# A change to a kernel

A Trainium2 kernel in raw Bass. Each change is traced through the code before it is run; then its result is given, and at the end why.

## The inputs

From the reference program:

~~~python
kernel_name = 'mk_adaln_ffn_d1_seqx_r8_f71a4a'
_drawn_inputs = setup_inputs
def setup_inputs(seed: int=0):
    np.random.seed(seed)
    _w = jnp.asarray
    def _rec_inputs():
        import jax
        import jax.numpy as jnp
        _rk = jax.random.key(seed)
        x = -8.015e-05 + 0.9999 * jax.random.normal(jax.random.fold_in(_rk, 1), (128, 32, 256), jnp.float32)
        _lenS = 32 - jax.random.randint(jax.random.fold_in(_rk, 7), (128,), 0, max(1, 32 // 4) + 1, jnp.int32)
        _lenS2 = 32 - jax.random.randint(jax.random.fold_in(_rk, 8), (128,), 0, max(1, 32 // 4) + 1, jnp.int32)
        cond_1024 = 0.00191187 + 0.999416 * jax.random.normal(jax.random.fold_in(_rk, 11), (128, 128), jnp.float32)
        return (x, cond_1024)
    x, cond_1024 = _rec_inputs()
    def _L0_cond_setup():
        import jax, jax.numpy as jnp
        import numpy as np
        B, N, V_DIM, Q_DIM = (32, 100, 256, 128)
        key = jax.random.key(seed)
        k1, k2, k3, k4 = jax.random.split(key, 4)
        v = jax.random.normal(k1, (B, N, V_DIM), dtype=jnp.float32)
        q = jax.random.normal(k2, (B, Q_DIM), dtype=jnp.float32)
        W3 = jax.random.normal(k3, (Q_DIM, V_DIM), dtype=jnp.float32) * (1.0 / np.sqrt(Q_DIM))
        b3 = jnp.zeros((V_DIM,), dtype=jnp.float32)
        W2 = jax.random.normal(k4, (V_DIM, V_DIM), dtype=jnp.float32) * (1.0 / np.sqrt(V_DIM))
        b2 = jnp.zeros((V_DIM,), dtype=jnp.float32)
        return {'v': v, 'q': q, 'W3': W3, 'b3': b3, 'W2': W2, 'b2': b2}
    _L0_cond_all = _L0_cond_setup()
    _L0_cond_in = {k: v for k, v in _L0_cond_all.items() if k in ('W3', 'b3', 'W2', 'b2')}
    del _L0_cond_all
    def _L0_ffn_setup():
        import jax, jax.numpy as jnp
        import numpy as np
        D_MODEL = 256
        HIDDEN = int(2 * D_MODEL * 4 / 3)
        def ternary_quant(w):
            s = jnp.mean(jnp.abs(w))
            q = jnp.clip(jnp.round(w / s), -1.0, 1.0) * s
            return w + jax.lax.stop_gradient(q - w)
        key = jax.random.key(seed)
        k0, k1, k2, k3 = jax.random.split(key, 4)
        x = jax.random.normal(k0, (4, 512, D_MODEL), dtype=jnp.float32)
        std_in = 1.0 / np.sqrt(D_MODEL)
        std_h = 1.0 / np.sqrt(HIDDEN)
        w1 = jax.random.uniform(k1, (HIDDEN, D_MODEL), jnp.float32, -std_in, std_in)
        w3 = jax.random.uniform(k2, (HIDDEN, D_MODEL), jnp.float32, -std_in, std_in)
        w2 = jax.random.uniform(k3, (D_MODEL, HIDDEN), jnp.float32, -std_h, std_h)
        return {'x': x, 'w1': w1, 'w3': w3, 'w2': w2}
    _L0_ffn_all = _L0_ffn_setup()
    _L0_ffn_in = {k: v for k, v in _L0_ffn_all.items() if k in ('w1', 'w3', 'w2')}
    del _L0_ffn_all
    return {'x': x, 'cond_1024': cond_1024, 'L0_cond_W3': _L0_cond_in['W3'], 'L0_cond_b3': _L0_cond_in['b3'], 'L0_cond_W2': _L0_cond_in['W2'], 'L0_cond_b2': _L0_cond_in['b2'], 'L0_ffn_w1': _L0_ffn_in['w1'], 'L0_ffn_w3': _L0_ffn_in['w3'], 'L0_ffn_w2': _L0_ffn_in['w2']}
def setup_inputs(seed=0):
    import zlib
    import numpy as np
    out = dict(_drawn_inputs(seed))
    spreads = {'L0_cond_b3': (0.0, 0.1), 'L0_cond_b2': (0.0, 0.8)}
    factors = {}
    for name, (base, spread) in spreads.items():
        noise = np.random.default_rng([zlib.crc32(name.encode()), seed]).standard_normal(out[name].shape)
        drawn = base * np.exp(spread * noise) if base else spread * noise
        out[name] = jnp.asarray(drawn.astype(out[name].dtype))
    for name, factor in factors.items():
        out[name] = (out[name] * factor).astype(out[name].dtype)
    return out
~~~

## The kernel

This version passes the check below.

~~~python
from contextlib import ExitStack
import concourse.bass as bass
from concourse import mybir
F32 = mybir.dt.float32
F32R = mybir.dt.float32r
BF16 = mybir.dt.bfloat16
ALU = mybir.AluOpType
ACT = mybir.ActivationFunctionType
AX = mybir.AxisListType
P = 128
WARM_UP = 5
BANK = 512
def adaln_ternary_ffn_kernel(nc, x, cond, W3, b3, W2, b2, w1, w3, w2, out):
    B, S, D = x.shape
    Q = cond.shape[1]
    H = w1.shape[0]
    DC = D // P
    HC = H // P
    HR = H - HC * P
    HR2 = 64
    RM = HR2 + HR
    W2_HALF = (HC + 1) // 2
    STEPS = HC + 1
    PARTS = [range(0, 2), range(2, STEPS)]
    LOADED = STEPS // 2
    GT = BANK
    NG = B * S // GT
    TT = GT // P
    HALVES = 2
    NH = NG * HALVES
    HT = GT // HALVES
    HB = HT // S
    HTT = TT // HALVES
    AHEAD = 2
    EARLY = AHEAD * HALVES
    SUMMED = (1, 2)
    NCT = 4
    SUM_AT = range(STEPS + 2, (NG - 1) * STEPS, STEPS)
    FIRST_OUT = 5
    TURNED = range(NG - 1)
    NC = 4
    BT = 32
    QB = P // BT
    QF = HALVES * HB
    HTB = HT // BT
    W_COUNT = float(H * D)
    assert B == P and Q == P and HR <= HR2 and RM <= P and NG == 8 and HT % S == 0 and DC == 2 and STEPS == 6 and EARLY == 4 and S == BT and len(SUM_AT) == NG - AHEAD
    x_v = x.rearrange("b s d -> (b s) d").rearrange("(g t p) d -> g p t d", t=TT, p=P)
    x_b = x.rearrange("b s d -> (b s) d").rearrange("(n b t) (c q e) -> n q t c b e", b=HTB, t=BT, c=DC, e=BT)
    out_b = out.rearrange("b s d -> (b s) d").rearrange("(g b t) (c q e) -> g q t c b e", b=GT // BT, t=BT, c=DC, e=BT)
    out_v = out.rearrange("b s d -> (b s) d").rearrange("(g t p) d -> g p t d", t=TT, p=P)
    with ExitStack() as ctx:
        def sb(name, shape, dt):
            return ctx.enter_context(nc.sbuf_tensor(name, shape, dt))
        def sem(name):
            return ctx.enter_context(nc.semaphore(name))
        cond_sb = sb("cond_sb", [P, Q], F32)
        b_rows = sb("b_rows", [2 * DC, P], F32)
        condT = sb("condT", [P, B], F32)
        b_cols = sb("b_cols", [P, 2 * DC], F32)
        b3_col = [b_cols[:, c:c + 1] for c in range(DC)]
        b2_col = [b_cols[:, DC + c:DC + c + 1] for c in range(DC)]
        W3_sb = sb("W3_sb", [P, D], F32)
        W2_sb = sb("W2_sb", [P, DC, D], F32)
        qT = sb("qT", [P, NH, DC, HB], F32)
        w1_sb = sb("w1_sb", [P, STEPS, D], F32)
        w3_sb = sb("w3_sb", [P, STEPS, D], F32)
        w2_sb = sb("w2_sb", [P, DC, H], F32)
        w1_t = sb("w1_t", [P, STEPS, D], BF16)
        w3_t = sb("w3_t", [P, STEPS, D], BF16)
        w2_t = sb("w2_t", [P, DC, H], BF16)
        abs_sums = sb("abs_sums", [P, 3, 2], F32)
        scales = sb("scales", [P, 3], F32)
        limits = sb("limits", [P, 3], F32)
        inverse = sb("inverse", [P, 3], F32)
        checked = sb("checked", [P, 3], F32)
        out_scale = sb("out_scale", [P, 1], F32)
        T13 = sb("T13", [P, DC, 2 * HC * P + 2 * HR2], F32R)
        T2 = sb("T2", [P, STEPS, D], F32R)
        ident = sb("ident", [P, P], F32)
        ident16 = sb("ident16", [P, P], BF16)
        ones = sb("ones", [P, P], F32)
        mix = sb("mix", [P, P], F32)
        warm = sb("warm", [P, 1], F32)
        xo = sb("xo", [P, AHEAD + 1, TT, D], F32)
        sizes = [sb(f"size{k}", [P, n], F32) for k, n in enumerate((STEPS * D, STEPS * D, DC * H))]
        xb = sb("xb", [P, NH, DC, HT], F32)
        turned = sb("turned", [P, 2, DC, GT], F32)
        xT = sb("xT", [P, 2, DC, HT], F32)
        vsum = sb("vsum", [P, 2, DC * HB], F32)
        y = sb("y", [P, 2, DC, HT], F32)
        x1 = sb("x1", [P, 2, DC, HT], F32)
        ct = sb("ct", [P, NCT, DC, HT], F32)
        c_hi = sb("c_hi", [P, NC, DC, GT], F32R)
        c_lo = sb("c_lo", [P, NC, DC, GT], F32R)
        silu = sb("silu", [P, 2, GT], F32)
        gf = sb("gf", [P, 3, GT], F32)
        g_hi = [sb(f"g_hi{j}", [P, GT], F32R) for j in range(HC)]
        g_lo = [sb(f"g_lo{j}", [P, GT], F32R) for j in range(HC)]
        g_rest = sb("g_rest", [P, GT], F32R)
        bank = ctx.enter_context(nc.psum_tensor("bank", [P, 8, BANK], F32))
        h1 = [bank[:, 2 * s, :] for s in range(2)]
        h3 = [bank[:, 2 * s + 1, :] for s in range(2)]
        o = [bank[:, 4 + b, :].rearrange("p (t d) -> p t d", t=2) for b in range(TT // 2)]
        o_turned = [bank[:, 4 + c, :] for c in range(DC)]
        o_last = bank[:, 6, 0:D]
        condT_ps = bank[:, 4, 0:B]
        b_cols_ps = bank[:, 3, 0:2 * DC]
        q_first_ps = bank[:, 5, 0:DC * QF].rearrange("p (c b) -> p c b", c=DC)
        q_rest_ps = bank[:, 4, 0:DC * (B - QF)].rearrange("p (c b) -> p c b", c=DC)
        sums_ps = [bank[:, b, 0:2] for b in (4, 5, 7)]
        w13_ps = [[bank[:, 2 + k + 2 * part, :].bitcast(BF16)[:, 0:DC * len(PARTS[part]) * P]
                   .rearrange("p (c n) -> p c n", c=DC) for part in range(2)] for k in range(2)]
        w2_ps = [bank[:, 4 + b, :].bitcast(BF16) for b in range(2)]
        def mixed_of(n):
            return bank[:, (6, 0, 2, 0)[n], :]
        def z_of(n):
            b = (7, 1, 7, 6)[n] if n < EARLY else (7, 6)[n % 2]
            return bank[:, b, :].rearrange("p (c n) -> p c n", c=DC)
        got_cond, got_W3, got_b = sem("got_cond"), sem("got_W3"), sem("got_b")
        got_W2 = [sem(f"got_W2_{k}") for k in range(DC)]
        got_w1, got_w3 = [[sem(f"got_w{k}_{part}") for part in range(2)] for k in (1, 3)]
        got_w2 = sem("got_w2")
        got_first = [sem(f"got_first{t}") for t in range(HTT)]
        got_half = [sem(f"got_half{n}") for n in range(1, EARLY)]
        got_blocks = [sem(f"got_blocks{n}") for n in range(NH)]
        got_group = sem("got_group")
        stored = sem("stored")
        turned_stored = [sem(f"turned_stored{s}") for s in range(2)]
        added = sem("added")
        const_ready = sem("const_ready")
        zeroed = sem("zeroed")
        mix_ready = sem("mix_ready")
        first_part_done = sem("first_part_done")
        condT_done, condT_copied = sem("condT_done"), sem("condT_copied")
        b_cols_done, b_cols_copied = sem("b_cols_done"), sem("b_cols_copied")
        q_done, q_ready, q_rest_ready = sem("q_done"), sem("q_ready"), sem("q_rest_ready")
        abs_done, sums_done, limit_done = sem("abs_done"), sem("sums_done"), sem("limit_done")
        scale_step = sem("scale_step")
        first_abs_done = sem("first_abs_done")
        ternary_done = [sem(f"ternary_done{k}") for k in range(3)]
        checked_done = sem("checked_done")
        first_hi_done, early_hi_done, early_lo_done = sem("first_hi_done"), sem("early_hi_done"), sem("early_lo_done")
        wT_done = sem("wT_done")
        part_done = [sem("w1_part_done"), sem("w3_part_done")]
        T1_copied, T3_copied, T2_copied = sem("T1_copied"), sem("T3_copied"), sem("T2_copied")
        mixed_done, xT_done, vsum_done, y_done, x1_done = sem("mixed_done"), sem("xT_done"), sem("vsum_done"), sem("y_done"), sem("x1_done")
        z_done, relu_done, c_hi_done, c_lo_done = sem("z_done"), sem("relu_done"), sem("c_hi_done"), sem("c_lo_done")
        h1_done, h3_done = sem("h1_done"), sem("h3_done")
        silu_done, g_done, g_hi_done, g_lo_done = sem("silu_done"), sem("g_done"), sem("g_hi_done"), sem("g_lo_done")
        o_done = [sem(f"o_done{b}") for b in range(2)]
        o_free = [sem(f"o_free{b}") for b in range(2)]
        block = ctx.enter_context(nc.Block())
        def by_batch(ap):
            return ap.rearrange("p (b s) -> p b s", s=S)
        def flat(ap):
            return ap.rearrange("p c n -> p (c n)")
        def over_sequence(ap):
            return ap.unsqueeze(2).broadcast_to([P, DC * HB, S])
        def half_of(tensor, n):
            return tensor[:, n // HALVES % NC, :, n % HALVES * HT:(n % HALVES + 1) * HT]
        def kept(g):
            return xo[:, min(g, AHEAD)]
        def rows_of(j):
            return slice(0, P) if j < HC else slice(0, HR)
        def summed_at(m):
            return (SUM_AT.index(m) + AHEAD) * HALVES if m in SUM_AT else None
        @block.sync
        def _(sp):
            for free in o_free:
                sp.sem_inc(free, 1)
            def load_half(n):
                g, h = n // HALVES, n % HALVES
                sp.dma_start(kept(g)[:, h * HTT:(h + 1) * HTT], x_v[g, :, h * HTT:(h + 1) * HTT]).then_inc(got_half[n - 1], 16)
            def load_w13(w_sb, w, got, between=None):
                cut = LOADED * P
                sp.dma_start(w_sb[:, 0:LOADED, :], w[0:cut, :].rearrange("(j p) d -> p j d", p=P)).then_inc(got[0], 16)
                if between is not None:
                    load_half(between)
                sp.dma_start(w_sb[:, LOADED:HC, :], w[cut:HC * P, :].rearrange("(j p) d -> p j d", p=P)).then_inc(got[1], 16)
                sp.dma_start(w_sb[0:HR, HC, :], w[HC * P:H, :]).then_inc(got[1], 16)
            sp.dma_start(kept(0)[:, 0], x_v[0, :, 0]).then_inc(got_first[0], 16)
            sp.dma_start(W3_sb[:], W3).then_inc(got_W3, 16)
            sp.dma_start(kept(0)[:, 1], x_v[0, :, 1]).then_inc(got_first[1], 16)
            load_half(1)
            for k in range(DC):
                sp.dma_start(W2_sb[:, k], W2[k * P:(k + 1) * P, :]).then_inc(got_W2[k], 16)
            load_half(2)
            sp.wait_ge(zeroed, 2)
            load_w13(w1_sb, w1, got_w1, between=3)
            load_w13(w3_sb, w3, got_w3)
            sp.dma_start(w2_sb[:], w2.rearrange("(c p) h -> p c h", p=P)).then_inc(got_w2, 16)
            def load_blocks(n):
                for q in range(QB):
                    sp.dma_start(xb[q * BT:(q + 1) * BT, n].rearrange("t c (b e) -> t c b e", e=BT), x_b[n, q]
                                 ).then_inc(got_blocks[n], 16)
            for n in [*range(EARLY, EARLY + 3 * HALVES), *range(EARLY), *range(EARLY + 3 * HALVES, NH)]:
                load_blocks(n)
            sp.dma_start(kept(NG - 1), x_v[NG - 1]).then_inc(got_group, 16)
            for g in TURNED:
                sp.wait_ge(added, DC * (g + 1))
                for q in range(QB):
                    sp.dma_start(out_b[g, q], turned[q * BT:(q + 1) * BT, g % 2].rearrange("t c (b e) -> t c b e", e=BT)
                                 ).then_inc(turned_stored[g % 2], 16)
            for b, t0, t1, n in ((0, 0, 2, 1), (1, 2, 3, 1), (1, 3, 4, 2)):
                sp.wait_ge(o_free[b], NG + n)
                sp.dma_start(out_v[NG - 1, :, t0:t1], kept(NG - 1)[:, t0:t1]).then_inc(stored, 16)
            sp.wait_ge(stored, 16 * (TT // 2 + 1))
            for s in range(2):
                sp.wait_ge(turned_stored[s], 16 * QB * len(TURNED[s::2]))
        @block.gpsimd
        def _(pool):
            nc.gpsimd.memset(ident[:], 0.0).then_inc(const_ready, 1)
            pool.wait_ge(const_ready, 1)
            nc.gpsimd.affine_select(out=ident[:], in_=ident[:], compare_op=ALU.not_equal, fill=1.0, base=0,
                                    pattern=[[-1, P]], channel_multiplier=1).then_inc(const_ready, 1)
            nc.gpsimd.memset(w1_sb[:, HC, :], 0.0).then_inc(zeroed, 1)
            nc.gpsimd.memset(w3_sb[:, HC, :], 0.0).then_inc(zeroed, 1)
            pool.wait_ge(const_ready, 2)
            nc.gpsimd.tensor_copy(ident16[:], ident[:]).then_inc(const_ready, 1)
            nc.gpsimd.memset(ones[:], 1.0).then_inc(const_ready, 1)
            nc.gpsimd.memset(T2[:, HC, :].bitcast(F32), 0.0).then_inc(zeroed, 1)
            nc.gpsimd.memset(g_rest[:].bitcast(F32), 0.0).then_inc(zeroed, 1)
            def scale_by_q(n):
                pool.wait_ge(y_done, n - EARLY + 1 + len(SUMMED))
                pool.wait_ge(z_done, n - 1)
                nc.gpsimd.tensor_tensor(by_batch(flat(x1[:, n % 2])), by_batch(flat(y[:, n % 2])),
                                        over_sequence(flat(qT[:, n])), ALU.mult).then_inc(x1_done, 1)
            def lo_of_c(n):
                pool.wait_ge(c_hi_done, n - EARLY + 1)
                nc.gpsimd.tensor_tensor(half_of(c_lo, n), ct[:, n % NCT], half_of(c_hi, n).bitcast(F32),
                                        ALU.subtract).then_inc(c_lo_done, 1)
            for n in range(HALVES):
                pool.wait_ge(relu_done, DC * (n + 1))
                nc.gpsimd.tensor_copy(half_of(c_hi, n), ct[:, n % NCT]).then_inc(first_hi_done, 1)
            pool.wait_ge(early_lo_done, 1)
            pool.wait_ge(x1_done, EARLY)
            for n in range(1, EARLY):
                if n < HALVES:
                    pool.wait_ge(first_hi_done, n + 1)
                else:
                    pool.wait_ge(early_hi_done, n - HALVES + 1)
                nc.gpsimd.tensor_tensor(half_of(c_lo, n), ct[:, n % NCT], half_of(c_hi, n).bitcast(F32),
                                        ALU.subtract).then_inc(early_lo_done, 1)
            def add_x(g):
                for c in range(DC):
                    pool.wait_ge(o_free[c], g + 2)
                    for h in range(HALVES):
                        pool.wait_ge(got_blocks[g * HALVES + h], 16 * QB)
                    there = turned[:, g % 2, c].rearrange("p (h n) -> p h n", h=HALVES)
                    nc.gpsimd.tensor_tensor(there, there, xb[:, g * HALVES:(g + 1) * HALVES, c], ALU.add).then_inc(added, 1)
            for n in range(EARLY, NH, HALVES):
                for i in range(HALVES):
                    scale_by_q(n + i)
                if n // HALVES > AHEAD:
                    add_x(n // HALVES - AHEAD)
                for i in range(HALVES):
                    lo_of_c(n + i)
            add_x(TURNED[-1])
        @block.scalar
        def _(act):
            act.dma_start(cond_sb[:], cond).then_inc(got_cond, 16)
            act.dma_start(b_rows[0:DC, :], b3.rearrange("(c p) -> c p", p=P)).then_inc(got_b, 16)
            act.dma_start(b_rows[DC:2 * DC, :], b2.rearrange("(c p) -> c p", p=P)).then_inc(got_b, 16)
            act.wait_ge(const_ready, 2)
            nc.scalar.activation(warm[:], ident[:, 0:1], ACT.Silu)
            act.wait_ge(condT_done, 1)
            nc.scalar.copy(condT[:], condT_ps).then_inc(condT_copied, 1)
            act.wait_ge(b_cols_copied, 1)
            act.wait_ge(q_done, 2 * DC)
            for c in range(DC):
                nc.scalar.activation(qT[:, HALVES:NH, c, :], q_rest_ps[:, c].rearrange("p (h b) -> p h b", b=HB), ACT.Relu,
                                     bias=b3_col[c]).then_inc(q_rest_ready, 1)
            def relu(n):
                act.wait_ge(z_done, n + 1)
                if n >= NCT + EARLY:
                    act.wait_ge(c_lo_done, n - NCT - EARLY + 1)
                elif n >= NCT:
                    act.wait_ge(early_lo_done, n - NCT + 1)
                for c in range(DC):
                    nc.scalar.activation(ct[:, n % NCT, c, :], z_of(n)[:, c, :], ACT.Relu, bias=b2_col[c]
                                         ).then_inc(relu_done, 1)
            def hi_of_c(n):
                act.wait_ge(relu_done, DC * (n + 1))
                nc.scalar.copy(half_of(c_hi, n), ct[:, n % NCT]).then_inc(c_hi_done, 1)
            def abs_sum(k, w_sb, part, got, count):
                act.wait_ge(got, count)
                flat_w = w_sb[:].rearrange("p a b -> p (a b)")
                half = LOADED * D if k < 2 else H
                cols = slice(part * half, (part + 1) * half)
                nc.scalar.activation(sizes[k][:, cols], flat_w[:, cols], ACT.Abs,
                                     accum_out=abs_sums[:, k, part:part + 1]).then_inc(abs_done, 1)
            def signs_of_T13(k, part, copied):
                act.wait_ge(part_done[k], part + 1)
                first, whole = PARTS[part][0], len(PARTS[part]) - part
                nc.scalar.activation(T13[:, :, (k * HC + first) * P:(k * HC + first + whole) * P],
                                     w13_ps[k][part][:, :, 0:whole * P], ACT.Sign).then_inc(copied, 1)
                if part:
                    rest = 2 * HC * P + k * HR2
                    nc.scalar.activation(T13[:, :, rest:rest + HR2], w13_ps[k][part][:, :, whole * P:whole * P + HR2],
                                         ACT.Sign).then_inc(copied, 1)
            def signs_of_T2():
                act.wait_ge(wT_done, 1)
                act.wait_ge(zeroed, 4)
                nc.scalar.activation(T2[:, 0:W2_HALF, :],
                                     w2_ps[0][:, 0:W2_HALF * D].rearrange("p (j d) -> p j d", d=D), ACT.Sign
                                     ).then_inc(T2_copied, 1)
            def signs_of_T2_end():
                nc.scalar.activation(T2[:, W2_HALF:HC, :],
                                     w2_ps[1][:, 0:(HC - W2_HALF) * D].rearrange("p (j d) -> p j d", d=D), ACT.Sign
                                     ).then_inc(T2_copied, 1)
                for row in (0, HR2):
                    nc.scalar.activation(T2[row:row + HR, HC, :],
                                         w2_ps[1][0:HR, (HC - W2_HALF) * D:(STEPS - W2_HALF) * D], ACT.Sign
                                         ).then_inc(T2_copied, 1)
            relu(0)
            abs_sum(0, w1_sb, 0, got_w1[0], 16)
            abs_sum(0, w1_sb, 1, got_w1[1], 32)
            relu(1)
            abs_sum(1, w3_sb, 0, got_w3[0], 16)
            abs_sum(1, w3_sb, 1, got_w3[1], 32)
            signs_of_T13(0, 0, T1_copied)
            relu(2)
            signs_of_T13(1, 0, T3_copied)
            abs_sum(2, w2_sb, 1, got_w2, 16)
            def silu_step(m):
                j = m % STEPS
                r = rows_of(j)
                act.wait_ge(h1_done, m + 1)
                if m >= 2:
                    act.wait_ge(g_done, m - 1)
                nc.scalar.activation(silu[r, m % 2, :], h1[j % 2][r], ACT.Silu, scale=checked[r, 0:1]
                                     ).then_inc(silu_done, 1)
            def hi_step(m):
                j = m % STEPS
                act.wait_ge(g_done, m + 1)
                hi = g_hi[j][:] if j < HC else g_rest[0:HR, :]
                nc.scalar.copy(hi, gf[rows_of(j), m % 3, :]).then_inc(g_hi_done, 1)
            act.wait_ge(checked_done, 1)
            silu_step(0)
            relu(3)
            signs_of_T13(0, 1, T1_copied)
            signs_of_T13(1, 1, T3_copied)
            for m in range(NG * STEPS):
                n = summed_at(m)
                if n is not None:
                    hi_step(m)
                    for i in range(HALVES):
                        relu(n + i)
                        hi_of_c(n + i)
                if m + 1 < NG * STEPS:
                    silu_step(m + 1)
                if n is None:
                    hi_step(m)
                if m == 1:
                    signs_of_T2()
                if m == 2:
                    signs_of_T2_end()
        @block.tensor
        def _(pe):
            def mix_x(n):
                if n:
                    pe.wait_ge(got_half[n - 1], 16)
                if n == 3:
                    pe.wait_ge(x1_done, 2)
                if n == 2:
                    pe.wait_ge(b_cols_done, 1)
                mixed = mixed_of(n)
                for t in range(HTT):
                    if n == 0 and t == 1:
                        transpose_b()
                        project_q(q_first_ps, slice(0, QF))
                    if n == 0:
                        pe.wait_ge(got_first[t], 16)
                    for c in range(DC):
                        there = mixed[:, c * HT + t * P:c * HT + (t + 1) * P]
                        rows = kept(n // HALVES)[:, n % HALVES * HTT + t, c * P:(c + 1) * P]
                        if n in SUMMED:
                            last = pe.transpose(there, rows, ident[:])
                        else:
                            last = pe.matmul(there, rows, mix[:], start=True, stop=True)
                last.then_inc(mixed_done, 1)
            def project_q(q_ps, sequences):
                pe.wait_ge(got_W3, 16)
                pe.wait_ge(condT_copied, 1)
                for c in range(DC):
                    pe.matmul(q_ps[:, c], W3_sb[:, c * P:(c + 1) * P], condT[:, sequences], start=True, stop=True
                              ).then_inc(q_done, 1)
            def transpose_b():
                pe.wait_ge(got_b, 16 * 2)
                pe.transpose(b_cols_ps, b_rows[:], ident[0:2 * DC, 0:2 * DC]).then_inc(b_cols_done, 1)
            def project_by_parts(n):
                z = z_of(n)
                for k in range(DC):
                    if n == 0:
                        pe.wait_ge(got_W2[k], 16)
                    if k:
                        pe.wait_ge(x1_done, n + 1)
                    else:
                        pe.wait_ge(first_part_done, n + 1)
                    for c in range(DC):
                        last = pe.matmul(z[:, c, :], W2_sb[:, k, c * P:(c + 1) * P], x1[:, n % 2, k, :],
                                         start=(k == 0 and c == 0), stop=(k == DC - 1), skip_group_check=True)
                last.then_inc(z_done, 1)
            def project_c(n):
                pe.wait_ge(x1_done, n + 1)
                if n >= EARLY:
                    pe.wait_ge(relu_done, DC * (n - n % HALVES))
                elif n == 2:
                    pe.wait_ge(relu_done, DC)
                z = z_of(n)
                for c in range(DC):
                    if c and n == 2:
                        pe.wait_ge(const_ready, 4)
                        pe.wait_ge(q_rest_ready, DC)
                        sum_partitions(0)
                    if c and n == 3:
                        pe.wait_ge(x1_done, EARLY - 1)
                        transpose_w13(0, 0, w1_t)
                        pe.wait_ge(q_ready, DC)
                        sum_partitions(1)
                    for k in range(DC):
                        last = pe.matmul(z[:, c, :], W2_sb[:, k, c * P:(c + 1) * P], x1[:, n % 2, k, :],
                                         start=(k == 0), stop=(k == DC - 1))
                last.then_inc(z_done, 1)
            def sum_partitions(k):
                if k == 2:
                    pe.wait_ge(first_abs_done, 1)
                pe.wait_ge(abs_done, (2, 4, 5)[k])
                pe.matmul(sums_ps[k], ones[:], abs_sums[:, k, :], start=True, stop=True).then_inc(sums_done, 1)
            def transpose_w13(k, part, w_t):
                pe.wait_ge(ternary_done[k], part + 1)
                for c in range(DC):
                    for i, j in enumerate(PARTS[part]):
                        last = pe.transpose(w13_ps[k][part][:, c, i * P:(i + 1) * P], w_t[:, j, c * P:(c + 1) * P],
                                            ident16[:])
                last.then_inc(part_done[k], 1)
            def transpose_w2():
                pe.wait_ge(ternary_done[2], 1)
                pe.wait_ge(T3_copied, 3)
                for j in range(STEPS):
                    rows = P if j < HC else HR
                    for c in range(DC):
                        col = (j % W2_HALF) * D + c * P
                        last = pe.transpose(w2_ps[j // W2_HALF][0:rows, col:col + P], w2_t[:, c, j * P:j * P + rows],
                                            ident16[:])
                last.then_inc(wT_done, 1)
            filler = nc.const_aps.tensor(1.0, [P, BANK], BF16)
            for _ in range(WARM_UP):
                pe.matmul(bank[:, 7, :], filler[:, 0:P], filler, start=True, stop=True)
            pe.wait_ge(const_ready, 2)
            pe.wait_ge(got_cond, 16)
            pe.transpose(condT_ps, cond_sb[:], ident[:]).then_inc(condT_done, 1)
            def keep_busy(n):
                for _ in range(n):
                    pe.matmul(bank[:, 7, 0:P], filler[:, 0:P], filler[:, 0:P], start=True, stop=True)
            keep_busy(2)
            pe.wait_ge(mix_ready, 6)
            mix_x(0)
            project_q(q_rest_ps, slice(QF, B))
            mix_x(1)
            project_by_parts(0)
            mix_x(2)
            project_by_parts(1)
            mix_x(3)
            project_c(2)
            project_c(3)
            def hidden_product(m, dst, col, done):
                g, j = m // STEPS, m % STEPS
                w = P if j < HC else RM
                passes = [(k, part) for k in range(DC) for part in (c_hi, c_lo)]
                for i, (k, part) in enumerate(passes):
                    last = pe.matmul(dst[j % 2][0:w, :], T13[:, k, col:col + w], part[:, g % NC, k, :],
                                     start=(i == 0), stop=(i == len(passes) - 1))
                last.then_inc(done, 1)
            def h1_step(m):
                j = m % STEPS
                g = m // STEPS
                if j == 0 and g < AHEAD:
                    pe.wait_ge(early_lo_done, HALVES * (g + 1))
                elif j == 0:
                    pe.wait_ge(c_lo_done, HALVES * (g - AHEAD + 1))
                if m >= 2:
                    pe.wait_ge(g_done, m - 1)
                hidden_product(m, h1, (j if j < HC else 2 * HC) * P, h1_done)
            def h3_step(m):
                hidden_product(m, h3, (HC + m % STEPS) * P, h3_done)
            def output_share(m, b, tiles):
                g, j = m // STEPS, m % STEPS
                pe.wait_ge(g_lo_done, m + 1)
                parts = [(g_hi[j], P), (g_lo[j], P)] if j < HC else [(g_rest, RM)]
                if j == 0:
                    pe.wait_ge(o_free[b], g + 1)
                for i, (part, rows) in enumerate(parts):
                    for n, (t, out_ps) in enumerate(tiles.items()):
                        last = pe.matmul(out_ps, part[0:rows, t * P:(t + 1) * P], T2[0:rows, j, :],
                                         start=(j == 0 and i == 0 and n == 0), stop=(j == HC),
                                         skip_group_check=True)
                if j == HC:
                    last.then_inc(o_done[b], 1)
            def turned_step(m):
                g, j = m // STEPS, m % STEPS
                pe.wait_ge(g_lo_done, m + 1)
                parts = [(g_hi[j], P), (g_lo[j], P)] if j < HC else [(g_rest, RM)]
                if m == 0:
                    pe.wait_ge(T2_copied, 4)
                for c in range(DC):
                    if j == 0:
                        pe.wait_ge(o_free[c], g + 1)
                    for i, (part, rows) in enumerate(parts):
                        last = pe.matmul(o_turned[c], T2[0:rows, j, c * P:(c + 1) * P], part[0:rows, :],
                                         start=(j == 0 and i == 0), stop=(j == HC))
                    if j == HC:
                        last.then_inc(o_done[c], 1)
            def output_step(m):
                if m // STEPS in TURNED:
                    turned_step(m)
                    return
                for b in range(TT // 2):
                    output_share(m, b, {2 * b + t: o[b][:, t, :] for t in range(2)})
            pe.wait_ge(x1_done, EARLY)
            pe.wait_ge(T1_copied, 1)
            h1_step(0)
            transpose_w13(1, 0, w3_t)
            h1_step(1)
            pe.wait_ge(relu_done, DC * HALVES)
            pe.wait_ge(T3_copied, 1)
            h3_step(0)
            transpose_w13(0, 1, w1_t)
            h3_step(1)
            transpose_w13(1, 1, w3_t)
            pe.wait_ge(relu_done, DC * (EARLY - 1))
            sum_partitions(2)
            LAST = (NG - 1) * STEPS
            for m in range(NG * STEPS):
                j = m % STEPS
                if m >= 2:
                    if m == 2:
                        pe.wait_ge(T1_copied, 3)
                    h1_step(m)
                    if m == 2:
                        pe.wait_ge(T3_copied, 3)
                    if j < HC:
                        h3_step(m)
                if m == 2:
                    transpose_w2()
                n = summed_at(m)
                if n is not None:
                    project_c(n)
                    project_c(n + 1)
                ready = m - 2
                if FIRST_OUT <= m < LAST + 2 and (ready % STEPS != 0 or n is not None):
                    if m == FIRST_OUT:
                        for late in range(ready):
                            output_step(late)
                    elif ready % STEPS == 1 and summed_at(m - 1) is None:
                        output_step(ready - 1)
                    output_step(ready)
            pe.wait_ge(relu_done, DC * NH)
            last_tiles = [(0, {0: o[0][:, 0, :], 1: o[0][:, 1, :]}), (1, {2: o[1][:, 0, :]}), (1, {3: o_last})]
            for j in range(STEPS - 3):
                for b, tiles in last_tiles:
                    output_share(LAST + j, b, tiles)
            for b, tiles in last_tiles:
                for j in range(STEPS - 3, STEPS):
                    output_share(LAST + j, b, tiles)
        @block.vector
        def _(dve):
            def scale_mixed(n):
                dve.wait_ge(q_rest_ready, DC)
                if n in SUMMED:
                    dve.wait_ge(y_done, nth_summed(n))
                else:
                    dve.wait_ge(mixed_done, n + 1)
                if n >= 2:
                    dve.wait_ge(z_done, n - 1)
                whole = flat(y[:, n % 2]) if n in SUMMED else mixed_of(n)
                nc.vector.tensor_tensor(by_batch(flat(x1[:, n % 2])), by_batch(whole),
                                        over_sequence(flat(qT[:, n])), ALU.mult).then_inc(x1_done, 1)
            def scale_by_parts(n):
                if n in SUMMED:
                    dve.wait_ge(y_done, nth_summed(n))
                else:
                    dve.wait_ge(mixed_done, n + 1)
                for k, done in enumerate((first_part_done, x1_done)):
                    whole = y[:, n % 2, k] if n in SUMMED else mixed_of(n)[:, k * HT:(k + 1) * HT]
                    nc.vector.tensor_tensor(by_batch(x1[:, n % 2, k]), by_batch(whole),
                                            qT[:, n, k].unsqueeze(2).broadcast_to([P, HB, S]), ALU.mult).then_inc(done, 1)
            def transpose_x(n):
                dve.wait_ge(got_blocks[n], 16 * QB)
                if n >= EARLY + 2:
                    dve.wait_ge(y_done, nth_summed(n - 2))
                nc.vector.transpose(flat(xT[:, n % 2]), flat(xb[:, n])).then_inc(xT_done, 1)
            def transposed(n):
                return mixed_of(n) if n in SUMMED else flat(xT[:, n % 2])
            def nth_summed(n):
                return SUMMED.index(n) + 1 if n in SUMMED else n - EARLY + 1 + len(SUMMED)
            def sum_sequence(n):
                if n in SUMMED:
                    dve.wait_ge(mixed_done, n + 1)
                else:
                    dve.wait_ge(xT_done, n - EARLY + 1)
                nc.vector.tensor_reduce(vsum[:, n % 2, :], by_batch(transposed(n)), AX.X, ALU.add).then_inc(vsum_done, 1)
            def add_sum(n):
                dve.wait_ge(vsum_done, nth_summed(n))
                if n >= EARLY:
                    dve.wait_ge(x1_done, max(n - 1, SUMMED[-1] + 1))
                nc.vector.scalar_tensor_tensor(
                    out=by_batch(flat(y[:, n % 2])), in0=by_batch(transposed(n)), scalar=float(S),
                    in1=over_sequence(vsum[:, n % 2, :]), op0=ALU.mult, op1=ALU.add).then_inc(y_done, 1)
            def early_lo(n):
                dve.wait_ge(first_hi_done, n + 1)
                nc.vector.tensor_tensor(half_of(c_lo, n), ct[:, n % NCT], half_of(c_hi, n).bitcast(F32),
                                        ALU.subtract).then_inc(early_lo_done, 1)
            def early_hi(n):
                dve.wait_ge(relu_done, DC * (n + 1))
                nc.vector.tensor_copy(half_of(c_hi, n), ct[:, n % NCT]).then_inc(early_hi_done, 1)
            def flat_weight(w):
                return w[:].rearrange("p a b -> p (a b)")
            def abs_sum(k, w_sb, n, got):
                dve.wait_ge(got, 16)
                nc.vector.scalar_tensor_tensor(out=sizes[k][:, 0:n], in0=flat_weight(w_sb)[:, 0:n], scalar=-1.0,
                                               in1=flat_weight(w_sb)[:, 0:n], op0=ALU.mult, op1=ALU.max,
                                               accum_out=abs_sums[:, k, 0:1]).then_inc(first_abs_done, 1)
            def limit(k):
                dve.wait_ge(sums_done, k + 1)
                nc.vector.tensor_scalar(limits[:, k:k + 1], sums_ps[k][:, 0:1], sums_ps[k][:, 1:2], 0.5 / W_COUNT,
                                        ALU.add, ALU.mult).then_inc(limit_done, 1)
            def above_limit(k, w_sb, w_t, cols):
                dve.wait_ge(limit_done, k + 1)
                nc.vector.scalar_tensor_tensor(out=flat_weight(w_t)[:, cols], in0=sizes[k][:, cols],
                                               scalar=limits[:, k:k + 1], in1=flat_weight(w_sb)[:, cols],
                                               op0=ALU.is_gt, op1=ALU.mult).then_inc(ternary_done[k], 1)
            def check_scales(cols, step):
                nc.vector.tensor_scalar(scales[:, cols], limits[:, cols], 2.0, None, ALU.mult).then_inc(scale_step, 1)
                dve.wait_ge(scale_step, step + 1)
                nc.vector.reciprocal(inverse[:, cols], scales[:, cols]).then_inc(scale_step, 1)
                dve.wait_ge(scale_step, step + 2)
                nc.vector.scalar_tensor_tensor(out=checked[:, cols], in0=inverse[:, cols], scalar=0.0,
                                               in1=scales[:, cols], op0=ALU.mult, op1=ALU.add
                                               ).then_inc(checked_done, 1)
            nc.vector.memset(mix[:], 0.0).then_inc(mix_ready, 1)
            dve.wait_ge(mix_ready, 1)
            for i in range(P // S):
                nc.vector.memset(mix[i * S:(i + 1) * S, i * S:(i + 1) * S], 1.0).then_inc(mix_ready, 1)
            dve.wait_ge(const_ready, 2)
            dve.wait_ge(mix_ready, 5)
            nc.vector.scalar_tensor_tensor(out=mix[:], in0=ident[:], scalar=float(S), in1=mix[:], op0=ALU.mult,
                                           op1=ALU.add).then_inc(mix_ready, 1)
            dve.wait_ge(b_cols_done, 1)
            nc.vector.tensor_copy(b_cols[:], b_cols_ps).then_inc(b_cols_copied, 1)
            dve.wait_ge(b_cols_copied, 1)
            dve.wait_ge(q_done, DC)
            for c in range(DC):
                nc.vector.tensor_scalar(qT[:, 0:HALVES, c, :], q_first_ps[:, c].rearrange("p (h b) -> p h b", b=HB), b3_col[c],
                                        0.0, ALU.add, ALU.max).then_inc(q_ready, 1)
            dve.wait_ge(q_ready, DC)
            parts = [slice(part[0] * D, (part[-1] + 1) * D) for part in PARTS]
            scale_by_parts(0)
            for n in SUMMED:
                sum_sequence(n)
                add_sum(n)
                if n < HALVES:
                    scale_by_parts(n)
                else:
                    scale_mixed(n)
            early_lo(0)
            scale_mixed(3)
            limit(0)
            above_limit(0, w1_sb, w1_t, parts[0])
            limit(1)
            above_limit(1, w3_sb, w3_t, parts[0])
            check_scales(slice(0, 1), 0)
            above_limit(0, w1_sb, w1_t, parts[1])
            above_limit(1, w3_sb, w3_t, parts[1])
            abs_sum(2, w2_sb, H, got_w2)
            early_hi(2)
            def g_step(m):
                g, j = m // STEPS, m % STEPS
                r = rows_of(j)
                dve.wait_ge(silu_done, m + 1)
                if m >= 3:
                    dve.wait_ge(g_lo_done, m - 2)
                if j < HC:
                    dve.wait_ge(h3_done, g * HC + j + 1)
                second = h3[j % 2] if j < HC else h1[j % 2][HR2:RM, :]
                if g == 0:
                    nc.vector.tensor_tensor(gf[r, m % 3, :], silu[r, m % 2, :], second, ALU.mult).then_inc(g_done, 1)
                else:
                    nc.vector.scalar_tensor_tensor(out=gf[r, m % 3, :], in0=second, scalar=out_scale[r], in1=silu[r, m % 2, :],
                                                   op0=ALU.mult, op1=ALU.mult).then_inc(g_done, 1)
            def lo_step(m):
                j = m % STEPS
                dve.wait_ge(g_hi_done, m + 1)
                hi = g_hi[j][:] if j < HC else g_rest[0:HR, :]
                lo = g_lo[j][:] if j < HC else g_rest[HR2:RM, :]
                nc.vector.tensor_tensor(lo, gf[rows_of(j), m % 3, :], hi.bitcast(F32), ALU.subtract
                                        ).then_inc(g_lo_done, 1)
            def residual(g, b, out_ps, t0, t1, done):
                dve.wait_ge(o_done[b], done)
                dve.wait_ge(got_group, 16)
                xg = kept(g)[:, t0:t1, :]
                nc.vector.tensor_tensor(xg, out_ps, xg, ALU.add).then_inc(o_free[b], 1)
            def scale_and_add_x(c):
                dve.wait_ge(o_free[c], 2)
                for n in range(HALVES):
                    dve.wait_ge(got_blocks[n], 16 * QB)
                there = turned[:, 0, c].rearrange("p (h n) -> p h n", h=HALVES)
                nc.vector.scalar_tensor_tensor(out=there, in0=there, scalar=out_scale[:, 0:1], in1=xb[:, 0:HALVES, c],
                                               op0=ALU.mult, op1=ALU.add).then_inc(added, 1)
            def turn(g, c):
                dve.wait_ge(o_done[c], g + 1)
                if g - 2 in TURNED:
                    dve.wait_ge(turned_stored[g % 2], 16 * QB * (g // 2))
                nc.vector.transpose(turned[:, g % 2, c], o_turned[c]).then_inc(o_free[c], 1)
            def due_in(steps, m):
                n = summed_at(m + steps)
                return n if n is not None and n > EARLY else EARLY if summed_at(m + steps - 1) == EARLY else None
            for m in range(NG * STEPS + 1):
                g, j = m // STEPS, m % STEPS
                if 0 < g < NG and j == 2:
                    for c in range(DC):
                        turn(g - 1, c)
                if m < NG * STEPS:
                    g_step(m)
                if m:
                    lo_step(m - 1)
                if m == 1:
                    early_hi(3)
                if m == 0:
                    limit(2)
                    above_limit(2, w2_sb, w2_t, slice(0, DC * H))
                if m == 5:
                    check_scales(slice(1, 3), 2)
                    dve.wait_ge(checked_done, 2)
                    nc.vector.tensor_tensor(out_scale[:], checked[:, 1:2], checked[:, 2:3], ALU.mult
                                            ).then_inc(scale_step, 1)
                    dve.wait_ge(scale_step, 5)
                if summed_at(m + 6) is not None:
                    transpose_x(summed_at(m + 6))
                n = due_in(6, m)
                if n is not None:
                    sum_sequence(n)
                n = due_in(5, m)
                if n is not None:
                    add_sum(n)
                n = due_in(4, m)
                if n is not None:
                    transpose_x(n + 1)
                n = due_in(3, m)
                if n is not None:
                    sum_sequence(n + 1)
                n = due_in(2, m)
                if n is not None:
                    add_sum(n + 1)
                if m == STEPS + 2:
                    for c in range(DC):
                        scale_and_add_x(c)
            residual(NG - 1, 0, o[0], 0, 2, NG)
            residual(NG - 1, 1, o[1][:, 0:1, :], 2, 3, NG)
            residual(NG - 1, 1, o_last.unsqueeze(1), 3, 4, NG + 1)
_INS = ["x", "cond_1024", "L0_cond_W3", "L0_cond_b3", "L0_cond_W2", "L0_cond_b2", "L0_ffn_w1", "L0_ffn_w3", "L0_ffn_w2"]
_OUTS = [((128, 32, 256), "float32")]
def kernel(**inputs):
    import numpy as _np
    import concourse.bacc as _bacc
    from concourse import mybir as _mybir
    from concourse.bass_utils import run_bass_kernel_spmd as _run
    nc = _bacc.Bacc("TRN2", target_bir_lowering=False, num_devices=1)
    arrays, args = {}, []
    for name in _INS:
        a = _np.ascontiguousarray(inputs[name])
        arrays[f"in_{name}_dram"] = a
        args.append(nc.dram_tensor(f"in_{name}_dram", a.shape, _mybir.dt.from_np(a.dtype), kind="ExternalInput").ap())
    for i, (shape, dtype) in enumerate(_OUTS):
        dt = _mybir.dt.from_np(_np.dtype(dtype))
        args.append(nc.dram_tensor(f"out_{i}_dram", shape, dt, kind="ExternalOutput").ap())
    adaln_ternary_ffn_kernel(nc, *args)
    r = _run(nc, [arrays], core_ids=[0])
    return r.results[0]["out_0_dram"]
~~~

## The check

Each version is built for the chip and then run in the instruction-level simulator with its race detector on. The run must end, and the outputs must be finite and agree with the reference within bounds. A version can fail by a data race, a semaphore race, a deadlock, NaN or inf, wrong values, a read of memory that it has not written, or a refusal by the build. The simulator fills memory that was never written with NaN and refuses most reads of bytes that still belong to an earlier tile.

## Change 1, to the kernel above

~~~diff
--- before.py
+++ after.py
@@ -106,8 +106,7 @@
         o_last = bank[:, 6, 0:D]
         condT_ps = bank[:, 4, 0:B]
         b_cols_ps = bank[:, 3, 0:2 * DC]
-        q_first_ps = bank[:, 5, 0:DC * QF].rearrange("p (c b) -> p c b", c=DC)
-        q_rest_ps = bank[:, 4, 0:DC * (B - QF)].rearrange("p (c b) -> p c b", c=DC)
+        qT_ps = bank[:, 5, 0:DC * B].rearrange("p (c b) -> p c b", c=DC)
         sums_ps = [bank[:, b, 0:2] for b in (4, 5, 7)]
         w13_ps = [[bank[:, 2 + k + 2 * part, :].bitcast(BF16)[:, 0:DC * len(PARTS[part]) * P]
                    .rearrange("p (c n) -> p c n", c=DC) for part in range(2)] for k in range(2)]
@@ -117,8 +116,7 @@
         def z_of(n):
             b = (7, 1, 7, 6)[n] if n < EARLY else (7, 6)[n % 2]
             return bank[:, b, :].rearrange("p (c n) -> p c n", c=DC)
-        got_cond, got_W3, got_b = sem("got_cond"), sem("got_W3"), sem("got_b")
-        got_W2 = [sem(f"got_W2_{k}") for k in range(DC)]
+        got_cond, got_W3, got_W2, got_b = sem("got_cond"), sem("got_W3"), sem("got_W2"), sem("got_b")
         got_w1, got_w3 = [[sem(f"got_w{k}_{part}") for part in range(2)] for k in (1, 3)]
         got_w2 = sem("got_w2")
         got_first = [sem(f"got_first{t}") for t in range(HTT)]
@@ -183,8 +181,7 @@
             sp.dma_start(W3_sb[:], W3).then_inc(got_W3, 16)
             sp.dma_start(kept(0)[:, 1], x_v[0, :, 1]).then_inc(got_first[1], 16)
             load_half(1)
-            for k in range(DC):
-                sp.dma_start(W2_sb[:, k], W2[k * P:(k + 1) * P, :]).then_inc(got_W2[k], 16)
+            sp.dma_start(W2_sb[:], W2.rearrange("(c p) n -> p c n", p=P)).then_inc(got_W2, 16)
             load_half(2)
             sp.wait_ge(zeroed, 2)
             load_w13(w1_sb, w1, got_w1, between=3)
@@ -267,9 +264,9 @@
             act.wait_ge(condT_done, 1)
             nc.scalar.copy(condT[:], condT_ps).then_inc(condT_copied, 1)
             act.wait_ge(b_cols_copied, 1)
-            act.wait_ge(q_done, 2 * DC)
+            act.wait_ge(q_done, DC)
             for c in range(DC):
-                nc.scalar.activation(qT[:, HALVES:NH, c, :], q_rest_ps[:, c].rearrange("p (h b) -> p h b", b=HB), ACT.Relu,
+                nc.scalar.activation(qT[:, HALVES:NH, c, :], qT_ps[:, c, QF:B].rearrange("p (h b) -> p h b", b=HB), ACT.Relu,
                                      bias=b3_col[c]).then_inc(q_rest_ready, 1)
             def relu(n):
                 act.wait_ge(z_done, n + 1)
@@ -369,7 +366,7 @@
                 for t in range(HTT):
                     if n == 0 and t == 1:
                         transpose_b()
-                        project_q(q_first_ps, slice(0, QF))
+                        project_q()
                     if n == 0:
                         pe.wait_ge(got_first[t], 16)
                     for c in range(DC):
@@ -380,11 +377,11 @@
                         else:
                             last = pe.matmul(there, rows, mix[:], start=True, stop=True)
                 last.then_inc(mixed_done, 1)
-            def project_q(q_ps, sequences):
+            def project_q():
                 pe.wait_ge(got_W3, 16)
                 pe.wait_ge(condT_copied, 1)
                 for c in range(DC):
-                    pe.matmul(q_ps[:, c], W3_sb[:, c * P:(c + 1) * P], condT[:, sequences], start=True, stop=True
+                    pe.matmul(qT_ps[:, c, :], W3_sb[:, c * P:(c + 1) * P], condT[:], start=True, stop=True
                               ).then_inc(q_done, 1)
             def transpose_b():
                 pe.wait_ge(got_b, 16 * 2)
@@ -392,8 +389,6 @@
             def project_by_parts(n):
                 z = z_of(n)
                 for k in range(DC):
-                    if n == 0:
-                        pe.wait_ge(got_W2[k], 16)
                     if k:
                         pe.wait_ge(x1_done, n + 1)
                     else:
@@ -412,12 +407,12 @@
                 for c in range(DC):
                     if c and n == 2:
                         pe.wait_ge(const_ready, 4)
-                        pe.wait_ge(q_rest_ready, DC)
                         sum_partitions(0)
                     if c and n == 3:
                         pe.wait_ge(x1_done, EARLY - 1)
                         transpose_w13(0, 0, w1_t)
                         pe.wait_ge(q_ready, DC)
+                        pe.wait_ge(q_rest_ready, DC)
                         sum_partitions(1)
                     for k in range(DC):
                         last = pe.matmul(z[:, c, :], W2_sb[:, k, c * P:(c + 1) * P], x1[:, n % 2, k, :],
@@ -457,8 +452,9 @@
             keep_busy(2)
             pe.wait_ge(mix_ready, 6)
             mix_x(0)
-            project_q(q_rest_ps, slice(QF, B))
+            keep_busy(3)
             mix_x(1)
+            pe.wait_ge(got_W2, 16)
             project_by_parts(0)
             mix_x(2)
             project_by_parts(1)
@@ -652,7 +648,7 @@
             dve.wait_ge(b_cols_copied, 1)
             dve.wait_ge(q_done, DC)
             for c in range(DC):
-                nc.vector.tensor_scalar(qT[:, 0:HALVES, c, :], q_first_ps[:, c].rearrange("p (h b) -> p h b", b=HB), b3_col[c],
+                nc.vector.tensor_scalar(qT[:, 0:HALVES, c, :], qT_ps[:, c, 0:QF].rearrange("p (h b) -> p h b", b=HB), b3_col[c],
                                         0.0, ALU.add, ALU.max).then_inc(q_ready, 1)
             dve.wait_ge(q_ready, DC)
             parts = [slice(part[0] * D, (part[-1] + 1) * D) for part in PARTS]
~~~

### Trace

**Step 1. The diff, hunk by hunk.**
- H1: `q_first_ps` (bank 5) and `q_rest_ps` (bank 4) become one `qT_ps` in bank 5, columns 0:256.
- H2, H3: two semaphores `got_W2[k]` become one `got_W2`, and two loads become one load of `W2_sb`.
- H4: ACT waits `q_done` at DC instead of 2*DC and reads `qT_ps[:, c, QF:B]`.
- H5, H6: `project_q()` takes no arguments and writes all 128 sequences into bank 5.
- H7: the waits on `got_W2[k]` leave `project_by_parts`.
- H8: the PE wait on `q_rest_ready` moves from before `sum_partitions(0)` to before `sum_partitions(1)`.
- H9: the second `project_q` becomes `keep_busy(3)` in bank 7, and `pe.wait_ge(got_W2, 16)` precedes `project_by_parts(0)`.
- H10: DVE reads `qT_ps[:, c, 0:QF]`.

**Step 2. Shapes.** B = 128, S = 32, HT = 256, HB = 8, QF = 16, DC = 2. `qT_ps` holds 2*128 = 256 fp32, or 1024 bytes, inside one 2 KiB bank. Each matmul has stationary `W3_sb[:, c*128:(c+1)*128]` [128,128] and moving `condT[:]` [128,128], so its output is [128,128], which is `qT_ps[:, c, :]`.

The ACT input is columns 16:128, 112 of them, viewed as h=14, b=8. Its output `qT[:, 2:16, c, :]` is 14 by 8. The DVE input is 16 columns as h=2, b=8, against `qT[:, 0:2, c, :]`. Both sides match, and sequence b = 8n + i lands at `qT[:, n, c, i]` as before. All operands are fp32, and ACT and DVE may read PSUM.

**Step 3. The two matmuls in one bank.** Both have `start=True, stop=True`. The Trainium skill's PSUM page says that a first matmul clears the written-bits of the whole bank but not the data. Does the c=1 matmul spoil c=0? Columns 0:128 keep their data and nothing accumulates on them later. The split survives intact.

**Step 4. Counts on `q_done`.** `project_q()` now runs once, inside `mix_x(0)` at t = 1, giving increments 1 and 2. DVE waits `q_done, DC` = 2, and ACT waits 2. Value 2 means that both matmuls are complete. All increments come from PE, in program order, so no other set of increments can meet the wait. A leftover wait for 4 would hang, but the only waits printed on this semaphore are these two.

**Step 5. Is `condT` written first?** PE waits `condT_copied, 1`, ACT increments it after the copy from `condT_ps`, and that copy needs only `condT_done`. `transpose_b` precedes `project_q` and waits `got_b` at 32, from two ACT-issued loads. ACT later waits `b_cols_copied`, which DVE raises after `b_cols_done`. No cycle appears: condT copy, PE transpose of b, DVE copy, PE q, then the two readers.

**Step 6. ACT and DVE on bank 5.** Both now wait on `b_cols_copied, 1` and `q_done, 2`, and then read different columns of bank 5 with nothing between them. Is this a conflict? The bytes are disjoint (0:16 and 128:144 for DVE, 16:128 and 144:256 for ACT), both are reads, and the outputs are disjoint parts of `qT`. So there is no write in the pair and no ordinary data race.

The Trainium skill's PSUM page does say that two engines on one bank and quadrant collide on silicon, ScalarE reads with VectorE reads included. Whether the check's race detector applies that rule to two reads is not shown by any printed line. This remains the one open exposure.

**Step 7. Writers of bank 5 after the readers.** The next writer is `sum_partitions(1)`, at `sums_ps[1]` = bank 5 columns 0:2. Before it PE waits `q_ready, DC` (both DVE reads) and now `q_rest_ready, DC` (both ACT reads). Afterwards `w13_ps[1][1]` writes bank 5 behind `ternary_done[1]` at 2, which follows `limit(1)` on DVE. The reads are ordered before every overwrite.

**Step 8. Bank 4 without the wait.** `sum_partitions(0)` in `project_c(2)` lost `q_rest_ready`. Who read bank 4 earlier? Only the ACT copy of `condT_ps`, since `q_rest_ps` is gone. PE passed `condT_copied, 1` in `project_q`, earlier on the same queue, so that copy is over. `const_ready, 4` and `abs_done, 2` still guard `ones` and `abs_sums`. DVE's `limit(0)` waits `sums_done, 1`. The removed wait protected only the removed buffer.

**Step 9. Could the moved wait deadlock?** At `project_c(3)`, c=1, PE waits `q_rest_ready, 2`. ACT reaches those two activations before `relu(0)`, and they need only `q_done` = 2, raised much earlier. The preceding `x1_done, 3` also includes `scale_mixed(2)`, which itself waits `q_rest_ready, DC`. The value is already there.

**Step 10. Readers of `qT`.** `scale_by_parts(0)` and `(1)` use n = 0 and 1, written by DVE and followed by `dve.wait_ge(q_ready, DC)`. `scale_mixed(2)` and `(3)` wait `q_rest_ready, DC`. Pool's `scale_by_q(n)` from n = 4 waits `y_done` at 3 or more; that increment comes from DVE's `add_sum(4)`, which runs after `scale_mixed` saw `q_rest_ready`. The ACT writes are therefore ordered before Pool reads them.

**Step 11. W2.** The new load `W2.rearrange("(c p) n -> p c n", p=P)` puts row c*128+p at `W2_sb[p, c, :]`, the same place as the two slices. Partitions come from dim 0 on the SBUF side. One DMA raises `got_W2` by 16, and only the full 16 is waited for, before `project_by_parts(0)`, which is the first use of `W2_sb`. Later projections follow on the same PE queue. No printed line still indexes `got_W2[k]`.

**Step 12. `keep_busy(3)`.** It writes `bank[:, 7, 0:128]`, between `mix_x(0)` and `mix_x(1)`. Bank 7 has held only filler so far, and its first reader is `relu(0)` after `z_done, 1`. `project_by_parts(0)` begins with `start=True` at k=0, c=0 on z(0) in bank 7, clearing the bits of the bank; c=1 then overwrites columns 256:512 on clear bits and accumulates at k=1. Both writers are TensorE, whose matmuls complete in program order. The filler sums vanish.

**Step 13. Mixed banks.** `mix_x(0)` writes bank 6, `mix_x(1)` bank 0, `mix_x(2)` bank 2. None is bank 5, so DVE and ACT reading q meet no PE write there. `b_cols_ps` is in bank 3 and unchanged. The later trips of the main loop use banks 0 to 7 without `qT_ps`, long after Step 7.

**Step 14. Weighing.** Values, counts and buffer reuse all close. The riskiest new access is the pair of unordered ACT and DVE reads of bank 5: disjoint reads, with the later overwrite closed by `pe.wait_ge(q_rest_ready, DC)` before `sum_partitions(1)`. If the detector counts read against read in one bank, a conflict would be the first failure; otherwise nothing found stops the run. The forecast is a pass, with that reservation.

Verdict before the run: it passes the check (chance of passing: 69 in 100).

### Result

The version failed with a data race.

~~~text
PsumBankConflict: PSUM bank conflict (core 0): Activation READ(bank) and the earlier DVE READ(bank) both use PSUM bank 5, partitions 0-31, and nothing orders them: the earlier instruction is DVE instruction #9 and engine Activation is only synchronized with DVE instructions through #7.
Prior Instruction I-1574 : DVE TensorScalarPtr out=[dt.float32@qT_set+8:[[256, 128], [16, 2], [1, 8]]] in=[dt.float32@bank_set+2688:[[4096, 128], [1, 16]], dt.float32@b_cols_set+1:[[4, 128], [1, 1]], 0] op0=AluOpType.add reverse0=False op1=AluOpType.max reverse1=False apply_transpose=False is_tensor_scalar_addr=False is_scalar_tensor_tensor=False is_tensor_tensor_scan=False negate_second_output=False  update:S[q_ready]++1
Current Instruction I-323 : ACT Activation wait:S[q_done]>=2 out=[dt.float32@qT_set+32:[[256, 128], [16, 14], [1, 8]]] in=[dt.float32@bank_set+2576:[[4096, 128], [1, 112]], dt.float32@b_cols_set:[[4, 128], [1, 1]], 1, 0] func=ActivationFunctionType.Relu  update:S[q_rest_ready]++1
~~~

## Trying a fix

Step 6 left this open: DVE #9, the c=1 read at bank_set+2688, and ACT's c=0 read at bank_set+2576 share bank 5. ACT's order reaches only #7, the `b_cols_copied` copy. H4 set it off; ACT must wait for both `q_ready` increments.

~~~diff
--- before.py
+++ after.py
@@ -266,4 +266,5 @@
             act.wait_ge(b_cols_copied, 1)
             act.wait_ge(q_done, DC)
+            act.wait_ge(q_ready, DC)
             for c in range(DC):
                 nc.scalar.activation(qT[:, HALVES:NH, c, :], qT_ps[:, c, QF:B].rearrange("p (h b) -> p h b", b=HB), ACT.Relu,
~~~

Both DVE reads of `qT_ps` raise `q_ready`, and nothing else does, so a count of 2 orders them before ACT's two reads. DVE needs only `b_cols_copied` and `q_done` there, which depend on earlier ACT work alone, so no cycle forms. `sum_partitions(1)` already waits for both readers before overwriting bank 5. The remaining risk is a second bank conflict hidden by the first, for example around banks 4 or 7; none was found. Chance of passing: 92 in 100.

The patched version passed the check.

The passing run confirms that ordering DVE's reads before ACT's cures the conflict; the patched version was not run on a chip. The merged bank stays, and only the overlap of ACT's reads with DVE's goes. A `q_rest_ready` wait on DVE before its reads would also serve. The forecast's "depend on earlier ACT work alone" is too narrow: `q_done` also needs PE and the `W3_sb` load, though the ACT work it needs is earlier.

## Why change 1 failed

The deciding rule is on the Trainium skill's PSUM page: two engines may not access one bank and 32-partition quadrant at once, reads against reads included, even at disjoint columns. Before the change, separate banks protected these reads: 5 for DVE, 4 for ACT. The page reports a hardware error and wrong data on trn2, so on a chip the unordered pair would be at risk whenever the reads overlap in time.

The trace in hindsight. Step 6 left the pair open because whether the detector applies the rule to two reads "is not shown by any printed line". The check as printed does not mention PSUM banks, but nothing printed exempts reads either, and the PSUM page cited in the same step counts them.

Step 6's "no ordinary data race" judged by bytes, where the rule goes by bank and quadrant. Step 14 then forecast a pass over that exposure.

The printed waits already showed the missing order: both engines wait for `b_cols_copied` and `q_done`, and no `q_ready` wait stood before the activations. Step 7 and the conclusion of Step 9 hold, but both concern PE's waits for the two readers and never order ACT against DVE. Step 9's "they need only `q_done` = 2" is too narrow: the activations also stand behind ACT's wait for `b_cols_copied`, which is raised earlier too.

To carry over. When a change merges into one bank two PSUM buffers that different engines access, check that waits order those accesses against each other wherever they share a quadrant of the bank, even if both only read and their columns are disjoint.
